# Decoder layers: causal attention, cross-attention, expert mixing, gated recurrence

A Trainium2 kernel in raw Bass, and a series of changes to it. Each change is traced through the code, then its result is given.

The attention part handles `B = 4` sequences in `NG = 4` groups of four heads, with `G = b * NG + g` counting groups; three batches run in a hardware loop on each engine and the last is written out after it. In group `G` the tensor engine interleaves five `s_unit` calls for group `G + 1` with five `t_unit` calls for group `G`, over three two-bank PSUM slots; the vector engine takes row maxima of the first kind and the scalar engine exponentials of the second. Bank 6 carries the stacked keys, queries and maxima on their way to SBUF. Bank 7 carries the value sums: `values` writes them, the scalar engine copies them to `av_sb`, `tokens_first` writes their transpose back, and `divide` reads it and normalises. Every order between engines, and, apart from the tensor engine's accumulating matmuls, between dependent instructions of one engine, comes from semaphores whose counts are written by hand.

## The inputs

The reference program's inputs, by name, type and shape:

~~~text
x: float32 [4, 512, 128]
ctx_1024: float32 [4, 77, 128]
L0_attn_W_dq: float32 [32, 128]
L0_attn_W_uq: float32 [128, 32]
L0_attn_W_dkv: float32 [32, 128]
L0_attn_W_uk: float32 [128, 32]
L0_attn_W_uv: float32 [128, 32]
L0_attn_W_o: float32 [128, 128]
L0_ffn_gate_w1: float32 [128, 128]
L0_ffn_gate_b1: float32 [128]
L0_ffn_gate_w2: float32 [8, 128]
L0_ffn_gate_b2: float32 [8]
L0_ffn_W1: float32 [512, 128]
L0_ffn_b1: float32 [512]
L0_ffn_W2: float32 [128, 512]
L0_ffn_b2: float32 [128]
L0_ffn_TW1: float32 [8, 512, 128]
L0_ffn_Tb1: float32 [8, 512]
L0_ffn_TW2: float32 [8, 128, 512]
L0_ffn_Tb2: float32 [8, 128]
L1_attn_W_in: float32 [512, 128]
L1_attn_conv_w: float32 [256, 1, 4]
L1_attn_conv_b: float32 [256]
L1_attn_W_gates: float32 [512, 256]
L1_attn_b_gates: float32 [512]
L1_attn_forget_base: float32 [256]
L1_attn_W_out: float32 [128, 256]
L1_attn_gamma1: float32 [128]
L1_attn_gamma2: float32 [128]
L1_attn_W_grow: float32 [512, 128]
L1_attn_W_shrink: float32 [128, 256]
L1_xattn_W: float32 [128, 256]
L1_xattn_b: float32 [128]
L1_ffn_router_w: float32 [8, 128]
L1_ffn_router_b: float32 [8]
L1_ffn_w1: float32 [8, 128, 512]
L1_ffn_b1: float32 [8, 512]
L1_ffn_w2: float32 [8, 512, 128]
L1_ffn_b2: float32 [8, 128]
L1_ffn_gamma: float32 [128]
L1_ffn_beta: float32 [128]
~~~

## The kernel

This version passes the check below. Parts that the changes do not touch are left out, as marked.

~~~python
import numpy as np
from contextlib import ExitStack
import concourse.bass as bass
from concourse import mybir
P = 128
B = 4
T = 512
NT = T // P
NH = 16
HS = P // NH
NG = 4
HG = NH // NG
LAT = 32
VW = 32
CTX = 77
NE = 8
FC = 4
HC = 2
KCONV = 4
GW = HG * (T + 384 + 256 + 128)
UNIT = 1024
NU = GW // UNIT
EPS = 1e-5
NEG = -1e30
# ... lines 25 to 27 left out
ALU = mybir.AluOpType
ACT = mybir.ActivationFunctionType
AX = mybir.AxisListType
ATTN_PARTS = [("wdq", LAT, P), ("wuqT", LAT, P), ("wdkv", LAT, P), ("wuk", P, LAT), ("wuv", P, LAT),
              ("woT", P, P), ("ident", P, P), ("mask", P, P), ("kone", P, 1), ("headcol", P, HG)]
SELECTIONS = ("selqh", "selql", "selkh", "selkl")
REST_PARTS = [("gw1T", P, P), ("gb1", P, 1), ("gw2T", P, NE), ("gb2", NE, 1), ("W1T", P, FC * P),
# ... lines 35 to 40 left out
def columns(parts):
    at, out = 0, {}
    for name, rows, width in parts:
        out[name] = (at, rows, width)
        at += width
    return out, at
ATTN_AT, ATTN_W = columns(ATTN_PARTS)
REST_AT, REST_W = columns(REST_PARTS)
def segments(unit):
    width = [512, 384, 256, 128]
    if unit < 2:
        return [(j, 0, 512 * (j % 2), width[0]) for j in (2 * unit, 2 * unit + 1)]
    if unit < 4:
        return [(j, r, 512 * (j % 2) + c, width[r])
                for j in (2 * unit - 4, 2 * unit - 3) for r, c in ((1, 0), (3, 384))]
    return [(j, 2, 256 * j, width[2]) for j in range(HG)]
def slot(kind, g, u):
    return (g * 2 * NU + 2 * u + (kind == "keys")) % 3
def decoder_kernel(nc, x, ctxn, ctxT, attnw, selw, restw, rowsw, tw1, tw2, gb2row, out):
    es = ExitStack()
    with es:
        def sb(name, shape, dt=F32, stack=es):
            return stack.enter_context(nc.sbuf_tensor(name, shape, dt))
# ... lines 64 to 69 left out
        def wa(name):
            c, r, w = ATTN_AT[name]
            return aw[0:r, c:c + w]
        def wr(name):
            c, r, w = REST_AT[name]
            return rw[0:r, c:c + w]
# ... lines 76 to 142 left out
        ps = es.enter_context(nc.psum_tensor("ps", [P, 8, 512], F32))
        def bank(i, n=1):
            return ps[:, i, :] if n == 1 else ps[:, i:i + n, :]
# ... lines 146 to 158 left out
        S = {n: es.enter_context(nc.semaphore(n)) for n in names}
# ... lines 160 to 182 left out
        def _(pool):
            spare = pool.alloc_register("pool_spare")
            def wait_apart(sem, value):
                if isinstance(value, int):
                    pool.wait_ge(sem, value)
                    return
                pool.reg_mov(spare, value)
                value = pool.snap(spare)
                pool.wait_ge(S["pool_const"], 6)
                pool.wait_ge(sem, value)
# ... lines 193 to 200 left out
            def attention_rstd(b):
                wait_apart(S["a_ln_var"], b + 1)
                pool.tensor_scalar(a_vareps[:], a_meanvar[:, :, 1], 1.0, EPS, ALU.mult, ALU.add)\
                    .then_inc(S["a_eps_done"], 1)
                pool.wait_ge(S["a_eps_done"], b + 1)
                pool.tensor_tensor(a_rstd[:], a_vareps[:], halfpow[:, 0:NT], ALU.pow).then_inc(S["a_ln_rstd"], 1)
            def value_operand(b):
                wait_apart(S["v_ready"], b + 1)
                pool.tensor_copy(vx[:].rearrange("p i h d -> p (i h) d")[:, :, 0:HS],
                                 v_all[:].rearrange("p (n d) -> p n d", d=HS)).then_inc(S["vx_ready"], 1)
# ... lines 211 to 221 left out
            def batch(b, last):
                for g in range(NG):
                    for u in range(NU):
                        causal(b * NG + g, g, u)
                        if g == 0 and u == 0 and not last:
                            attention_rstd(b + 1)
                if not last:
                    pool.wait_ge(S["av_psum"], (b + 1) * NG)
                    value_operand(b + 1)
            attention_rstd(0)
# ... lines 232 to 238 left out
            def norm_rstd(k, b, both=False):
# ... lines 240 to 242 left out
                if k == RMS:
                    last = pool.tensor_scalar(vareps[:, b, 0:NT], sumsq[:, b, :], 1.0 / P, 0.0, ALU.mult, ALU.add)
                else:
                    last = pool.tensor_scalar(vareps[:, b, 0:NT], meanvar[:, b, :, 1], 1.0, EPS, ALU.mult, ALU.add)
                if both:
# ... lines 248 to 254 left out
            def hx_side_sum(b):
                pool.wait_ge(S["hx_done"], b + 1)
                pool.tensor_tensor(side[:, b], xs[:, b], y[:, b], ALU.add).then_inc(S["hx_side"], 1)
# ... lines 258 to 262 left out
            for b in range(B):
                if b >= 2:
                    pool.wait_ge(S["res_psum"], B + b - 1)
                for e in range(NE // 2):
                    pool.wait_ge(S["mixed_terms"], b * (NE // 2) + e + 1)
                    if e:
                        pool.wait_ge(S["pool_step"], n_step)
                    last = pool.tensor_tensor(mw2[:, b % 2], wr("W2T") if e == 0 else mw2[:, b % 2],
                                              hid[:, b % 2, e, :], ALU.add)
                    if e < NE // 2 - 1:
# ... lines 273 to 277 left out
            for b in range(B):
                pool.wait_ge(S["gates_sig"], 4 * b + 4)
                pool.wait_ge(S["conv_done"], b + 1)
                pool.tensor_tensor(rec[:, b % 2], hid[:, b % 2, 2:4, :], xc[:, b % 2], ALU.mult)\
                    .then_inc(S["sx_done"], 1)
                if b >= 2:
# ... lines 284 to 308 left out
        def _(act):
            act.wait_ge(S["attnw_loaded"], 16)
            act.activation(ident_b[:], wa("ident"), ACT.Copy).then_inc(S["act_const"], 1)
            act.activation(mask_b[:], wa("mask"), ACT.Copy).then_inc(S["act_const"], 1)
            act.activation(ident_r[:], wa("ident"), ACT.Copy).then_inc(S["act_const"], 1)
            act.wait_ge(S["selw_loaded"], 16)
            for n in range(4):
                act.activation(sel_r[:, n, :, :],
                               probs[:, 0, n * NG * P:(n + 1) * NG * P].rearrange("p (g c) -> p g c", g=NG),
                               ACT.Copy).then_inc(S["act_const"], 1)
            def norm_piece(b, src):
                act.wait_ge(S["a_lnT_psum"], b + 1)
                act.activation(a_xT[:], bank(src), ACT.Copy).then_inc(S["a_lnT_ready"], 1)
            def q_piece(b, src):
                act.wait_ge(S["q_psum"], b + 1)
                act.activation(qk_hi[:, b, 0, :], bank(src), ACT.Copy).then_inc(S["q_hi"], 1)
            def k_piece(b, src):
                act.wait_ge(S["k_psum"], b + 1)
                act.activation(qk_hi[:, b, 1, :], bank(src), ACT.Copy).then_inc(S["k_hi"], 1)
            def v_piece(b, src):
                act.wait_ge(S["v_psum"], b + 1)
                act.activation(v_all[:], bank(src), ACT.Copy).then_inc(S["v_ready"], 1)
            def k_stack(G, g, src):
                act.wait_ge(S["kstack_psum"], G + 1)
                if not (isinstance(G, int) and G == 0):
                    act.wait_ge(S["kmask_ready"], G * HG)
                act.activation(kstack[:], bank(src), ACT.Identity, bias=wa("kone"))\
                   .then_inc(S["kstack_ready"], 1)
            def q_stack(G, g, src):
                act.wait_ge(S["qstack_psum"], G + 1)
                act.activation(qstack[:, g % 2, :], bank(src), ACT.Copy).then_inc(S["qstack_ready"], 1)
            def m_stack(G, g):
                act.wait_ge(S["m_psum"], G + 1)
                act.activation(mstack[:, g % 2, :], bank(6), ACT.Copy).then_inc(S["mstack_ready"], 1)
            norm_piece(0, 6)
            q_piece(0, 0)
            k_piece(0, 1)
            v_piece(0, 2)
            k_stack(0, 0, 3)
            q_stack(0, 0, 4)
            k_stack(1, 1, 5)
            q_stack(1, 1, 7)
            m_stack(0, 0)
            def batch(b, last):
                for g in range(NG):
                    G = b * NG + g
                    for u in range(NU):
                        act.wait_ge(S["e_psum"], G * NU + u + 1)
                        act.activation(probs[:, g % 2, u * UNIT:(u + 1) * UNIT].rearrange("p (a n) -> p a n", a=2),
                                       bank(2 * slot("keys", g, u), 2), ACT.Exp, scale=float(HS) ** -0.5)\
                           .then_inc(S["exp_done"], 1)
                        if not (last and g >= NG - 2):
                            if u == 0:
                                k_stack(G + 2, g, 6)
                            if u == 1:
                                q_stack(G + 2, g, 6)
                        if not last:
                            if (g, u) == (0, 3):
                                norm_piece(b + 1, 6)
                            if (g, u) == (1, 2):
                                q_piece(b + 1, 6)
                            if (g, u) == (1, 3):
                                k_piece(b + 1, 6)
                            if (g, u) == (2, 2):
                                v_piece(b + 1, 6)
                    if not (last and g == NG - 1):
                        m_stack(G + 1, g + 1)
                    act.wait_ge(S["av_psum"], G + 1)
                    act.activation(av_sb[:], bank(7), ACT.Copy).then_inc(S["av_ready"], 1)
            with act.Fori(0, B - 1) as b:
                batch(b, False)
            batch(B - 1, True)
            def norm_T(k, b):
                act.wait_ge(S["lnT_psum"], k * B + b + 1)
                act.activation(xT[:, b, :], bank(4 + b), ACT.Copy).then_inc(S["lnT_ready"], 1)
            act.wait_ge(S["restw_loaded"], 80)
            act.activation(decay[:, 0, :], wr("fb"), ACT.Abs).then_inc(S["act_const"], 1)
            act.wait_ge(S["act_const"], 8)
            act.activation(decay[:, 1, :], decay[:, 0, :], ACT.Exp, scale=-1.0).then_inc(S["act_const"], 1)
            for b in range(B):
                norm_T(XA, b)
            for b in range(B):
                act.wait_ge(S["xa_psum"], b + 1)
                act.activation(gate_g[0:CTX, b % 2, b // 2, :], ps[0:CTX, b, :], ACT.Gelu)\
                   .then_inc(S["xa_gelu"], 1)
            for b in range(B):
                norm_T(FFN, b)
            for b in range(B):
                act.wait_ge(S["gate_psum"], b + 1)
                act.activation(rec[:, b // 2, b % 2, :], bank(b), ACT.Relu, bias=wr("gb1"), accum_out=hsum[:, b:b + 1])\
                   .then_inc(S["gate_sum"], 1)
            def mixed_terms(b):
                act.wait_ge(S["g_ready"], b + 1)
                if b >= 2:
                    act.wait_ge(S["res_psum"], B + b - 1)
                for e in range(NE // 2):
                    act.activation(hid[:, b % 2, e, :], tw2_sb[:, e, :], ACT.Copy, scale=gvec[:, b, e:e + 1])\
                       .then_inc(S["mixed_terms"], 1)
            def hidden(b):
                act.wait_ge(S["mb1_done"], b + 1)
                act.wait_ge(S["mix2_half"], b + 1)
                for f in range(FC):
                    act.wait_ge(S["u_psum"], b * FC + f + 1)
                    act.activation(hid[:, b % 2, f, :], bank(f), ACT.Gelu_apprx_tanh, bias=mb1_c[:, b, f:f + 1])\
                       .then_inc(S["u_ready"], 1)
            mixed_terms(0)
            mixed_terms(1)
            hidden(0)
            for b in range(1, B):
                if b + 1 < B:
                    mixed_terms(b + 1)
                hidden(b)
            for b in range(B):
                norm_T(REC, b)
            def gelu_conv(b):
                if b >= 2:
                    act.wait_ge(S["res_psum"], 2 * B + b - 1)
                act.wait_ge(S["z_psum"], 4 * b + 2)
                act.activation(gate_g[:, b % 2], bank(0, 2), ACT.Gelu).then_inc(S["zg_gelu"], 1)
                for c in range(HC):
                    act.wait_ge(S["z_psum"], 4 * b + 3 + c)
                    act.activation(xc[:, b % 2, c, :], bank(2 + c), ACT.Identity, bias=wr("convb")[:, c:c + 1],
                                   scale=wr("convw")[:, c * KCONV + 3:c * KCONV + 4]).then_inc(S["conv0"], 1)
            def gates(b):
                for n in range(4):
                    act.wait_ge(S["gates_psum"], 4 * b + n + 1)
                    act.activation(hid[:, b % 2, n, :], bank(4 + (4 * b + n) % 3), ACT.Sigmoid,
                                   bias=wr("bg")[:, n:n + 1]).then_inc(S["gates_sig"], 1)
            def decays(b):
                act.wait_ge(S["gates_sig"], 4 * b + 4)
                for c in range(HC):
                    last = act.activation(alpha[:, b % 2, c, :], hid[:, b % 2, c, :], ACT.Exp,
                                          scale=ndecay[:, c:c + 1])
                last.then_inc(S["alpha_done"], 1)
                act.wait_ge(S["alpha_done"], b + 1)
                act.activation(beta[:, b % 2], alpha[:, b % 2], ACT.Square).then_inc(S["act_const"], 1)
            def input_scale(b):
                act.wait_ge(S["act_const"], 10 + b)
                act.activation(beta[:, b % 2], beta[:, b % 2], ACT.Sqrt, scale=-1.0, bias=sqrt_bias[:])\
                   .then_inc(S["beta_done"], 1)
            act.wait_ge(S["dve_const"], REC_CONST)
# ... lines 450 to 471 left out
            for b in range(B):
                for f in range(FC):
                    act.wait_ge(S["h_psum"], b * FC + f + 1)
                    if b >= 2 and f == 0:
                        act.wait_ge(S["res_psum"], 5 * B + b - 1)
                    act.activation(hid[:, b % 2, f, :], bank(f), ACT.Relu, bias=wr("mb1")[:, f:f + 1])\
                       .then_inc(S["h_ready"], 1)
        @block.vector
        def _(dve):
            spare = dve.alloc_register("vector_spare")
            def attention_stats(b):
                for i in range(NT):
                    last = dve.bn_stats(a_stats[:, i, :], xs[:, b, i, :])
                last.then_inc(S["a_stats_done"], 1)
                if isinstance(b, int):
                    dve.wait_ge(S["a_stats_done"], b + 1)
                else:
                    dve.reg_mov(spare, b + 1)
                    done = dve.snap(spare)
                    dve.wait_ge(S["fold_copied"], 6)
                    dve.wait_ge(S["a_stats_done"], done)
                for i in range(NT):
                    last = dve.bn_aggr(a_meanvar[:, i, :], a_stats[:, i, :])
                last.then_inc(S["a_ln_var"], 1)
            def attention_norm(b):
                dve.wait_ge(S["a_ln_rstd"], b + 1)
                if not isinstance(b, int):
                    dve.wait_ge(S["a_lnT_psum"], b)
                for i in range(NT):
                    dve.tensor_scalar(a_xn[:, i, :], xs[:, b, i, :], a_meanvar[:, i, 0:1], a_rstd[:, i:i + 1],
                                      ALU.subtract, ALU.mult).then_inc(S["a_ln_norm"], 1)
            def low_part(b, n, src):
                dve.wait_ge(S["qk"[n] + "_hi"], b + 1)
                dve.tensor_tensor(qk_lo[:, b, n, :], bank(src), qk_hi[:, b, n, :].bitcast(F32), ALU.subtract)\
                   .then_inc(S["qk"[n] + "_lo"], 1)
            def head_keys(G, g):
                dve.wait_ge(S["kstack_ready"], G + 1)
                if not (isinstance(G, int) and G < 2):
                    dve.wait_ge(S["e_psum"], (G - 1) * NU)
                for j in range(HG):
                    dve.tensor_scalar(km[:, (g % 2) * HG + j, :], kstack[:], wa("headcol")[:, j:j + 1],
                                      None, ALU.mult).then_inc(S["kmask_ready"], 1)
            def maxima(G, g, u, at):
                dve.wait_ge(S["s_psum"], G * NU + u + 1)
                s = bank(2 * at, 2)
                neg = negmax[:, g % 2, :, :].rearrange("p i (j r) -> p i j r", j=HG)
                if u < 2:
                    last = dve.tensor_reduce(neg[:, 3, 2 * u:2 * u + 2, 24], s, AX.X, ALU.max, negate=True)
                elif u < 4:
                    j = 2 * u - 4
                    dve.tensor_reduce(neg[:, 2, j:j + 2, 24], s[:, :, 0:384], AX.X, ALU.max, negate=True)
                    last = dve.tensor_reduce(neg[:, 0, j:j + 2, 24], s[:, :, 384:512], AX.X, ALU.max, negate=True)
                else:
                    last = dve.tensor_reduce(neg[:, 1, :, 24], s.rearrange("p a (h n) -> p (a h) n", h=2),
                                             AX.X, ALU.max, negate=True)
                last.then_inc(S["max_done"], 1)
            def divide(b, g):
                dve.wait_ge(S["avT_psum"], b * NG + g + 1)
                v = bank(7).rearrange("p (i j r) -> p (i j) r", i=NT, j=HG)
                dve.reciprocal(rden[:], v[:, :, HS]).then_inc(S["av_den"], 1)
                dve.wait_ge(S["av_den"], b * NG + g + 1)
                for i in range(NT):
                    last = dve.tensor_tensor(
                        y[:, b, i, g * HG * HS:(g + 1) * HG * HS].rearrange("p (j d) -> p j d", j=HG),
                        v[:, i * HG:(i + 1) * HG, 0:HS],
                        rden[:, i * HG:(i + 1) * HG].unsqueeze(2).broadcast_to([P, HG, HS]), ALU.mult)
                last.then_inc(S["av_norm"], 1)
            dve.wait_ge(S["x_loaded"], 16)
            attention_stats(0)
            for n, (dst, r) in enumerate(((fold_a, P), (wq_T, P), (fold_b, LAT), (fold_c, LAT), (wk_T, P), (wv_T, P))):
                dve.wait_ge(S["fold_psum"], n + 1)
                dve.tensor_copy(dst if n in (0, 2, 3) else dst[:], ps[0:r, n, 0:P]).then_inc(S["fold_copied"], 1)
            attention_norm(0)
            dve.wait_ge(S["xs_loaded"], 16 * (B - 1))
            dve.wait_ge(S["pool_const"], 6)
            low_part(0, 0, 0)
            low_part(0, 1, 1)
            dve.tensor_copy(flag[:], ones[:, 0:1]).then_inc(S["av_norm"], 1)
            head_keys(0, 0)
            head_keys(1, 1)
            for u in range(NU):
                maxima(0, 0, u, u % 3)
            def batch(b, last):
                for g in range(NG):
                    G = b * NG + g
                    for u in range(NU):
                        if not (last and g == NG - 1):
                            maxima(G + 1, g + 1, u, slot("queries", g, u))
                        if g > 0 and u == 0:
                            divide(b, g - 1)
                        if not last:
                            if (g, u) == (0, 0):
                                attention_stats(b + 1)
                            if (g, u) == (0, 2):
                                attention_norm(b + 1)
                            if (g, u) == (1, 2):
                                low_part(b + 1, 0, 6)
                            if (g, u) == (1, 3):
                                low_part(b + 1, 1, 6)
                    if not (last and g >= NG - 2):
                        head_keys(G + 2, g)
                divide(b, NG - 1)
            with dve.Fori(0, B - 1) as b:
                batch(b, False)
            batch(B - 1, True)
            dve.wait_ge(S["restw_loaded"], 80)
            dve.wait_ge(S["act_const"], 9)
            n_const = 0
            def const(ins):
                nonlocal n_const
                ins.then_inc(S["dve_const"], 1)
                n_const += 1
                dve.wait_ge(S["dve_const"], n_const)
            e, d2, z, z2, acc = (decay[:, n, :] for n in (1, 2, 3, 4, 5))
            const(dve.tensor_scalar(d2, e, 2.0, None, ALU.add))
            const(dve.reciprocal(d2, d2))
            const(dve.tensor_tensor(z, e, d2, ALU.mult))
            const(dve.tensor_tensor(z2, z, z, ALU.mult))
            const(dve.tensor_scalar(acc, z2, 1.0 / 19, None, ALU.mult))
            for k in range(17, 1, -2):
                const(dve.scalar_tensor_tensor(acc, acc, 1.0 / k, z2, ALU.add, ALU.mult))
            const(dve.scalar_tensor_tensor(acc, acc, 1.0, z, ALU.add, ALU.mult))
            const(dve.tensor_scalar(decay[:, 6, :], wr("fb"), 0.0, -8.0, ALU.max, ALU.mult))
            const(dve.scalar_tensor_tensor(ndecay[:], acc, -16.0, decay[:, 6, :], ALU.mult, ALU.add))
            const(dve.tensor_scalar(wr("winT"), wr("winT"), wr("gamma1"), None, ALU.mult))
            const(dve.tensor_scalar(wr("growT"), wr("growT"), wr("gamma2"), None, ALU.mult))
            assert n_const == REC_CONST, n_const
            n_step = 0
            def step(ins):
                nonlocal n_step
                ins.then_inc(S["dve_step"], 1)
                n_step += 1
            def steps_done():
                dve.wait_ge(S["dve_step"], n_step)
# ... lines 606 to 621 left out
            def residual(b, product, n, base):
                dve.wait_ge(S["res_psum"], product * B + b + 1)
                dve.tensor_tensor(xs[:, b], bank(4 + b).rearrange("p (i c) -> p i c", i=NT), base, ALU.add)\
                   .then_inc(S["res_done"], 1)
                dve.wait_ge(S["res_done"], n * B + b + 1)
# ... lines 627 to 652 left out
            for b in range(B):
                dve.wait_ge(S["gate_sum"], b + 1)
                dve.tensor_scalar(hsum_b[:, b, :], ones[:], hsum[:, b:b + 1], 1.0 / T, ALU.mult, ALU.mult)\
                   .then_inc(S["gate_bcast"], 1)
            tb1 = wr("Tb1").rearrange("p (f e) -> p f e", f=FC)
            dve.wait_ge(S["pool_const"], 7)
            def gate_vector(b):
                dve.wait_ge(S["g_psum"], b + 1)
                dve.tensor_tensor(gvec[:, b, :], ps[:, b, 0:NE], gb2_sb[:], ALU.add)
                dve.tensor_scalar(g9[0:NE, b, :], ps[0:NE, b, P:2 * P], wr("gb2"), None, ALU.add)\
                   .then_inc(S["g_ready"], 1)
            def mixed_bias(b):
# ... lines 665 to 670 left out
                steps_done()
                dve.tensor_tensor(mb1_c[:, b, :], mb1_s[:, b, :], wr("b1"), ALU.add).then_inc(S["mb1_done"], 1)
            def mix_first(b):
                if b >= 2:
                    dve.wait_ge(S["u_psum"], FC * (b - 1))
                for e in range(NE):
                    last = dve.scalar_tensor_tensor(mw1[:, b % 2], tw1_sb[:, e, :], gvec[:, b, e:e + 1],
                                                    wr("W1T") if e == 0 else mw1[:, b % 2], ALU.mult, ALU.add)
                    if e < NE - 1:
                        step(last)
                        steps_done()
                last.then_inc(S["mix1_done"], 1)
# ... lines 683 to 740 left out
            def scaled(b):
                dve.wait_ge(S["ln_rstd"], RMS * B + b + 1)
                for i in range(NT):
                    dve.tensor_scalar(xn[:, b, i, :], y[:, b, i, :], rstd[:, b, i:i + 1], None, ALU.mult)\
                       .then_inc(S["ln_norm"], 1)
# ... lines 746 to 758 left out
            for b in range(B):
                dve.wait_ge(S["mg_gelu"], b + 1)
                dve.wait_ge(S["grow_psum"], 4 * b + 4)
                if b >= 2:
                    dve.wait_ge(S["res_psum"], 3 * B + b - 1)
                dve.tensor_tensor(rec[:, b % 2], bank(2, 2), gate_g[:, b % 2], ALU.mult).then_inc(S["mm_done"], 1)
            for b in range(B + 1):
                if b < B:
# ... lines 767 to 794 left out
        def _(pe):
            pe.wait_ge(S["attnw_loaded"], 16)
            def fold(n, lhsT, rhs, r, after):
                if after:
                    pe.wait_ge(S["fold_copied"], after)
                pe.matmul(ps[0:r, n, 0:P], lhsT, rhs, start=True, stop=True).then_inc(S["fold_psum"], 1)
# ... lines 801 to 806 left out
            def norm_piece(b, dst):
                for i in range(NT):
                    pe.wait_ge(S["a_ln_norm"], b * NT + i + 1)
                    last = pe.transpose(bank(dst)[:, i * P:(i + 1) * P], a_xn[:, i, :], wa("ident"))
                last.then_inc(S["a_lnT_psum"], 1)
            def q_piece(b, dst):
                pe.wait_ge(S["a_lnT_ready"], b + 1)
                pe.matmul(bank(dst), wq_T[:], a_xT[:], start=True, stop=True).then_inc(S["q_psum"], 1)
            def k_piece(b, dst):
                pe.matmul(bank(dst), wk_T[:], a_xT[:], start=True, stop=True).then_inc(S["k_psum"], 1)
            def v_piece(b, dst):
                for i in range(NT):
                    last = pe.matmul(bank(dst)[:, i * P:(i + 1) * P], a_xT[:, i * P:(i + 1) * P], wv_T[:],
                                     start=True, stop=True)
                last.then_inc(S["v_psum"], 1)
            def k_stack(b, g, dst):
                pe.wait_ge(S["k_lo"], b + 1)
                pe.matmul(bank(dst), sel_r[:, 2, g, :], qk_hi[:, b, 1, :], start=True, stop=False)
                pe.matmul(bank(dst), sel_r[:, 3, g, :], qk_lo[:, b, 1, :], start=False, stop=True)\
                  .then_inc(S["kstack_psum"], 1)
            def q_parts(b, g, dst, stop):
                pe.matmul(bank(dst), sel_r[:, 0, g, :], qk_hi[:, b, 0, :], start=True, stop=False)
                return pe.matmul(bank(dst), sel_r[:, 1, g, :], qk_lo[:, b, 0, :], start=False, stop=stop)
            def q_stack(b, g, dst):
                q_parts(b, g, dst, True).then_inc(S["qstack_psum"], 1)
            def s_unit(G, g, u, at):
                s = bank(2 * at, 2).rearrange("p a n -> p (a n)")
                for j, rank, c, w in segments(u):
                    i = NT - 1 - rank
                    if u < 2:
                        pe.wait_ge(S["kmask_ready"], G * HG + j + 1)
                    pe.matmul(s[:, c:c + w], qstack[:, g % 2, i * P:(i + 1) * P], km[:, (g % 2) * HG + j, 0:w],
                              start=True, stop=False)
                    last = pe.matmul(s[:, c + w - P:c + w], ident_b[:], mask_b[:], start=False, stop=True)
                last.then_inc(S["s_psum"], 1)
            def t_unit(g, u, at):
                s = bank(2 * at, 2).rearrange("p a n -> p (a n)")
                for j, i, c, w in segments(u):
                    last = pe.matmul(s[:, c:c + w], km[:, (g % 2) * HG + j, i * P:(i + 1) * P],
                                     mstack[:, g % 2, T - w:T], start=True, stop=True)
                last.then_inc(S["e_psum"], 1)
            def max_rows(b, g, G):
                pe.wait_ge(S["max_done"], (G + 1) * NU)
                q_parts(b, g, 6, False)
                for i in range(NT):
                    last = pe.matmul(bank(6)[:, i * P:(i + 1) * P], negmax[:, g % 2, i, :], ident_r[:],
                                     start=False, stop=(i == NT - 1))
                last.then_inc(S["m_psum"], 1)
            def values(b, g, G):
                pe.wait_ge(S["av_norm"], G + 1)
                if g == 0:
                    pe.wait_ge(S["vx_ready"], b + 1)
                for i, units in ((0, (0, 1)), (1, (2, 3)), (3, (2, 3)), (2, (4,))):
                    pe.wait_ge(S["sel_done"], G * NU + units[-1] + 1)
                    for j in range(HG):
                        u, c, w = next((u, c, w) for u in units for jj, r, c, w in segments(u) if jj == j and r == i)
                        last = pe.matmul(ps[j * VW:(j + 1) * VW, 7, T - w:T], vx[:, i, g * HG + j, :],
                                         probs[:, g % 2, u * UNIT + c:u * UNIT + c + w],
                                         start=(i == 0), stop=(i == 2), tile_position=(0, j * VW))
                last.then_inc(S["av_psum"], 1)
            def tokens_first(G):
                pe.wait_ge(S["av_ready"], G + 1)
                for i in range(NT):
                    last = pe.transpose(bank(7)[:, i * P:(i + 1) * P], av_sb[:, i * P:(i + 1) * P], wa("ident"))
                last.then_inc(S["avT_psum"], 1)
            norm_piece(0, 6)
            pe.wait_ge(S["fold_copied"], 6)
            q_piece(0, 0)
            k_piece(0, 1)
            v_piece(0, 2)
            pe.wait_ge(S["act_const"], 7)
            pe.wait_ge(S["q_lo"], 1)
            k_stack(0, 0, 3)
            q_stack(0, 0, 4)
            k_stack(0, 1, 5)
            q_stack(0, 1, 7)
            pe.wait_ge(S["v_ready"], 1)
            pe.wait_ge(S["kstack_ready"], 2)
            pe.wait_ge(S["qstack_ready"], 1)
            for u in range(NU):
                if u >= 3:
                    pe.wait_ge(S["max_done"], u - 2)
                s_unit(0, 0, u, u % 3)
            max_rows(0, 0, 0)
            def batch(b, last):
                for g in range(NG):
                    G = b * NG + g
                    nb, ng = (b, g + 1) if g + 1 < NG else (b + 1, 0)
                    ab, ag = (b, g + 2) if g + 2 < NG else (b + 1, g + 2 - NG)
                    has_next = not (last and g == NG - 1)
                    has_after = not (last and g >= NG - 2)
                    if has_next:
                        pe.wait_ge(S["qstack_ready"], G + 2)
                    for u in range(NU):
                        for kind in ("queries", "keys"):
                            n = g * 2 * NU + 2 * u + (kind == "keys")
                            if not has_next and kind == "queries":
                                continue
                            if not has_next and u > 0:
                                if u >= 3:
                                    pe.wait_ge(S["exp_done"], G * NU + u - 2)
                            elif n < 3:
                                pe.wait_ge(S["max_done"], (G + 1) * NU)
                            elif (n - 3) % 2 == 0:
                                m = n - 3
                                pe.wait_ge(S["max_done"], (b * NG + m // (2 * NU) + 1) * NU + m % (2 * NU) // 2 + 1)
                            else:
                                m = n - 3
                                pe.wait_ge(S["exp_done"], (b * NG + m // (2 * NU)) * NU + m % (2 * NU) // 2 + 1)
                            if kind == "keys" and u == 0:
                                if g > 0:
                                    tokens_first(G - 1)
                                pe.wait_ge(S["mstack_ready"], G + 1)
                            if kind == "keys":
                                t_unit(g, u, slot(kind, g, u))
                            else:
                                s_unit(G + 1, g + 1, u, slot(kind, g, u))
                        if has_after and u == 0:
                            k_stack(ab, ag, 6)
                        if has_after and u == 1:
                            pe.wait_ge(S["kstack_ready"], G + 3)
                            q_stack(ab, ag, 6)
                        if not last:
                            if (g, u) == (0, 3):
                                pe.wait_ge(S["qstack_ready"], G + 3)
                                norm_piece(b + 1, 6)
                            if (g, u) == (1, 2):
                                pe.wait_ge(S["qstack_ready"], G + 3)
                                q_piece(b + 1, 6)
                            if (g, u) == (1, 3):
                                pe.wait_ge(S["q_lo"], b + 2)
                                k_piece(b + 1, 6)
                            if (g, u) == (2, 2):
                                pe.wait_ge(S["qstack_ready"], G + 3)
                                v_piece(b + 1, 6)
                    if has_next:
                        if has_after:
                            pe.wait_ge(S["qstack_ready"], G + 3)
                        if not last and g == 0:
                            pe.wait_ge(S["a_lnT_ready"], b + 2)
                        if not last and g == 1:
                            pe.wait_ge(S["k_lo"], b + 2)
                        if not last and g == 2:
                            pe.wait_ge(S["v_ready"], b + 2)
                        max_rows(nb, ng, G + 1)
                    values(b, g, G)
                    if g == NG - 1:
                        tokens_first(G)
            with pe.Fori(0, B - 1) as b:
                batch(b, False)
            batch(B - 1, True)
            def norm_T(k, b):
                for i in range(NT):
                    pe.wait_ge(S["ln_norm"], (k * B + b) * NT + i + 1)
                    last = pe.transpose(bank(4 + b)[:, i * P:(i + 1) * P], xn[:, b, i, :], wa("ident"))
                last.then_inc(S["lnT_psum"], 1)
            def natural(dst, terms):
                for i in range(NT):
                    these = terms(slice(i * P, (i + 1) * P))
                    for m, (lhsT, rhs) in enumerate(these):
                        last = pe.matmul(bank(dst)[:, i * P:(i + 1) * P], lhsT, rhs,
                                         start=(m == 0), stop=(m == len(these) - 1))
                last.then_inc(S["res_psum"], 1)
            pe.wait_ge(S["csum_ready"], 1)
            for b in range(B):
                pe.matmul(bank(0)[:, b * P:(b + 1) * P], csum_b[:, b, :], wr("x2T"), start=True, stop=False)
                last = pe.matmul(bank(0)[:, b * P:(b + 1) * P], ones[0:1, :], wr("xb"), start=False, stop=True)
            last.then_inc(S["p2_psum"], 1)
            for b in range(B):
                norm_T(XA, b)
            pe.wait_ge(S["p2_ready"], 1)
            for b in range(B):
                pe.wait_ge(S["lnT_ready"], XA * B + b + 1)
                pe.matmul(ps[0:CTX, b, :], ctxT_sb[:, b, :], xT[:, b, :], start=True, stop=True)\
                  .then_inc(S["xa_psum"], 1)
            for b in range(B):
                pe.wait_ge(S["xa_prod"], b + 1)
                natural(4 + b, lambda t: [(xc[0:CTX, b % 2, b // 2, t], ctxn_sb[:, b, :])])
            for b in range(B):
                norm_T(FFN, b)
            for b in range(B):
                pe.wait_ge(S["lnT_ready"], FFN * B + b + 1)
                pe.matmul(bank(b), wr("gw1T"), xT[:, b, :], start=True, stop=True).then_inc(S["gate_psum"], 1)
            for b in range(B):
                pe.wait_ge(S["gate_bcast"], b + 1)
                pe.matmul(ps[:, b, 0:NE], hsum_b[:, b, :], wr("gw2T"), start=True, stop=True)
                pe.matmul(ps[0:NE, b, P:2 * P], wr("gw2T"), hsum_b[:, b, :], start=True, stop=True)\
                  .then_inc(S["g_psum"], 1)
            def ffn_product(b):
                pe.wait_ge(S["mix2_done"], b + 1)
                pe.wait_ge(S["u_ready"], FC * (b + 1))
                natural(4 + b, lambda t: [(hid[:, b % 2, f, t], mw2[:, b % 2, f * P:(f + 1) * P])
                                          for f in range(FC)] + [(g9[:, b, :], wr("tb2x"))])
            pe.wait_ge(S["g_ready"], B)
            for b in range(B):
# ... lines 1002 to 1008 left out
            for b in range(B):
                norm_T(REC, b)
            wg = wr("wgT").rearrange("p (c n) -> p c n", c=HC)
            def inputs(b):
                pe.wait_ge(S["lnT_ready"], REC * B + b + 1)
                if b == 0:
                    pe.wait_ge(S["u_ready"], FC * B)
                for n in range(4):
                    if b and n == 0:
                        pe.wait_ge(S["zg_gelu"], b)
                    if b and n == 2:
                        pe.wait_ge(S["conv_done"], b)
                    pe.matmul(bank(n), wr("winT")[:, n * P:(n + 1) * P], xT[:, b, :], start=True, stop=True)\
                      .then_inc(S["z_psum"], 1)
            def gates(b):
# ... lines 1024 to 1032 left out
            def recurrent_product(b):
                pe.wait_ge(S["hm_done"], b + 1)
                if b:
                    pe.wait_ge(S["hx_done"], b)
                natural(7, lambda t: [(rec[:, b % 2, c, t], wr("woutT")[:, c * P:(c + 1) * P]) for c in range(HC)])
            inputs(0)
            inputs(1)
# ... lines 1040 to 1051 left out
            def shrink_product(b):
                pe.wait_ge(S["mm_done"], b + 1)
                natural(4 + b, lambda t: [(rec[:, b % 2, c, t], wr("shrinkT")[:, c * P:(c + 1) * P])
                                          for c in range(HC)])
            for b in range(B):
                pe.wait_ge(S["lnT_ready"], RMS * B + b + 1)
                for n in range(4):
                    if b and n == 0:
                        pe.wait_ge(S["mg_gelu"], b)
                    if b and n == 2:
                        pe.wait_ge(S["mm_done"], b)
                    pe.matmul(bank(n), wr("growT")[:, n * P:(n + 1) * P], xT[:, b, :], start=True, stop=True)\
                      .then_inc(S["grow_psum"], 1)
                if b:
# ... lines 1066 to 1069 left out
            for b in range(B):
                pe.wait_ge(S["lnT_ready"], XA2 * B + b + 1)
                natural(4 + b, lambda t: [(xT[:, b, t], wr("x1T"))])
            for b in range(B):
                norm_T(EXPERT, b)
            def expert_product(b):
                pe.wait_ge(S["h_ready"], FC * (b + 1))
                natural(4 + b, lambda t: [(hid[:, b % 2, f, t], wr("m2")[:, f * P:(f + 1) * P])
                                          for f in range(FC)])
            for b in range(B):
# ... lines 1080 to 1088 left out
REC_CONST = 18
def kernel(**inputs):
# ... lines 1091 to 1094 left out
    def chunked(w):
        n = w.shape[0] // P
        return w.reshape(n, P, w.shape[1]).transpose(1, 0, 2).reshape(P, -1)
    def per_chunk(v):
        return v.reshape(-1, P).T
# ... lines 1100 to 1129 left out
    }
    def packed(parts, at, width, values):
        m = _np.zeros((P, width), _np.float32)
        for name, r, w in parts:
            c = at[name][0]
            assert values[name].shape == (r, w), (name, values[name].shape)
            m[0:r, c:c + w] = values[name]
        return m
# ... lines 1138 to 1150 left out
    for name, v in arrays.items():
        v = _np.ascontiguousarray(v)
        sent["in_" + name] = v
        args.append(nc.dram_tensor("in_" + name, v.shape, mybir.dt.from_np(v.dtype), kind="ExternalInput").ap())
    args.append(nc.dram_tensor("out_0", (B, T, P), F32, kind="ExternalOutput").ap())
# ... lines 1156 to 1159 left out
~~~

## The check

Each version is built for the chip and then run in the instruction-level simulator with its race detector on. The run must end, and the outputs must be finite and agree with the reference within bounds. A version can fail by a data race (a PSUM bank conflict among them), a semaphore race, a deadlock, NaN or inf, wrong values, a read of memory that it has not written, or a refusal by the build. The simulator fills memory that was never written with NaN and refuses most reads of bytes that still belong to an earlier tile.

## Change 1, to the kernel above

~~~diff
--- before.py
+++ after.py
@@ -570,7 +570,7 @@
                                 low_part(b + 1, 1, 6)
                     if not (last and g >= NG - 2):
                         head_keys(G + 2, g)
-                divide(b, NG - 1)
+                    divide(b, g)
             with dve.Fori(0, B - 1) as b:
                 batch(b, False)
             batch(B - 1, True)
~~~

The vector engine's `divide` call after the group loop becomes `divide(b, g)` at the end of every group, and the call `divide(b, g - 1)` at `u == 0` stays. Two things are to be checked: whether `values`, waiting for `av_norm` at `G + 1`, overwrites bank 7 only after every earlier `divide` has read it, and whether each `av_den` wait covers the `reciprocal` into `rden` just before it.

The `tensor_copy` into `flag` raises `av_norm` to 1, and every `divide` adds 1. With `b = 0` the vector queue now holds `divide(0, 0)` at the end of group 0 and again at `g = 1`, `u == 0`. `values` for `G = 1` waits for 2, which the first call supplies, so the count does not cover the second call's reads of bank 7.

`av_den` is 1 after the first call's `reciprocal`. The second call waits for `avT_psum` at 1 and `av_den` at 1, both already reached. Its `reciprocal` therefore writes `rden` with nothing ordering it behind the four `tensor_tensor` of the first call that read `rden`: their increment goes to `av_norm`, awaited in `values`, and `maxima(2, 2, 0)` in between waits only for `s_psum`. This write is a data race.

The uncovered read of `rden` comes one step later in the same call. `divide(0, 1)` also finds `av_den` at its 2 too early; the Trainium skill's VectorE page says such a same-engine read can be stale.

Verdict: it fails with a data race.

Result: the version failed with a data race.

~~~text
RaceCondition: Single-core race (core 0)
WRITE(rden) without proper synchronization with prior op READ(rden) which is DVE instruction #61, but this WRITE is only synchronized with DVE instructions through #60.
Prior Instruction I-1272 : DVE TensorTensor out=[dt.float32@y_set:R[DVE_tmp_1277][[2048, 128], [1, 32]]] in=[dt.float32@ps_set+3584:[[4096, 128], [32, 4], [1, 8]], dt.float32@rden_set:[[16, 128], [1, 4], [0, 8]]] op=AluOpType.mult 
Current Instruction I-1309 : DVE Reciprocal wait:S[avT_psum]>=R[DVE_tmp_1188] out=[dt.float32@rden_set:[[16, 128], [1, 16]]] in=[dt.float32@ps_set+3592:[[4096, 128], [32, 16]]]  update:S[av_den]++1
~~~

## Change 2, to the kernel above

~~~diff
--- before.py
+++ after.py
@@ -371,10 +371,10 @@
                                 k_piece(b + 1, 6)
                             if (g, u) == (2, 2):
                                 v_piece(b + 1, 6)
+                    act.wait_ge(S["av_psum"], G + 1)
+                    act.activation(av_sb[:], bank(7), ACT.Copy).then_inc(S["av_ready"], 1)
                     if not (last and g == NG - 1):
                         m_stack(G + 1, g + 1)
-                    act.wait_ge(S["av_psum"], G + 1)
-                    act.activation(av_sb[:], bank(7), ACT.Copy).then_inc(S["av_ready"], 1)
             with act.Fori(0, B - 1) as b:
                 batch(b, False)
             batch(B - 1, True)
@@ -395,7 +395,7 @@
                 norm_T(FFN, b)
             for b in range(B):
                 act.wait_ge(S["gate_psum"], b + 1)
-                act.activation(rec[:, b // 2, b % 2, :], bank(b), ACT.Relu, bias=wr("gb1"), accum_out=hsum[:, b:b + 1])\
+                act.activation(rec[:, 0, 0, :], bank(b), ACT.Relu, bias=wr("gb1"), accum_out=hsum[:, b:b + 1])\
                    .then_inc(S["gate_sum"], 1)
             def mixed_terms(b):
                 act.wait_ge(S["g_ready"], b + 1)
@@ -557,8 +557,6 @@
                     for u in range(NU):
                         if not (last and g == NG - 1):
                             maxima(G + 1, g + 1, u, slot("queries", g, u))
-                        if g > 0 and u == 0:
-                            divide(b, g - 1)
                         if not last:
                             if (g, u) == (0, 0):
                                 attention_stats(b + 1)
@@ -570,7 +568,7 @@
                                 low_part(b + 1, 1, 6)
                     if not (last and g >= NG - 2):
                         head_keys(G + 2, g)
-                divide(b, NG - 1)
+                    divide(b, g)
             with dve.Fori(0, B - 1) as b:
                 batch(b, False)
             batch(B - 1, True)
@@ -895,6 +893,7 @@
                     ab, ag = (b, g + 2) if g + 2 < NG else (b + 1, g + 2 - NG)
                     has_next = not (last and g == NG - 1)
                     has_after = not (last and g >= NG - 2)
+                    pe.wait_ge(S["mstack_ready"], G + 1)
                     if has_next:
                         pe.wait_ge(S["qstack_ready"], G + 2)
                     for u in range(NU):
@@ -913,10 +912,6 @@
                             else:
                                 m = n - 3
                                 pe.wait_ge(S["exp_done"], (b * NG + m // (2 * NU)) * NU + m % (2 * NU) // 2 + 1)
-                            if kind == "keys" and u == 0:
-                                if g > 0:
-                                    tokens_first(G - 1)
-                                pe.wait_ge(S["mstack_ready"], G + 1)
                             if kind == "keys":
                                 t_unit(g, u, slot(kind, g, u))
                             else:
@@ -939,6 +934,8 @@
                             if (g, u) == (2, 2):
                                 pe.wait_ge(S["qstack_ready"], G + 3)
                                 v_piece(b + 1, 6)
+                    values(b, g, G)
+                    tokens_first(G)
                     if has_next:
                         if has_after:
                             pe.wait_ge(S["qstack_ready"], G + 3)
@@ -949,9 +946,6 @@
                         if not last and g == 2:
                             pe.wait_ge(S["v_ready"], b + 2)
                         max_rows(nb, ng, G + 1)
-                    values(b, g, G)
-                    if g == NG - 1:
-                        tokens_first(G)
             with pe.Fori(0, B - 1) as b:
                 batch(b, False)
             batch(B - 1, True)
~~~

Each group now issues `values`, the `av_sb` copy and `tokens_first` before the next `max_rows` and `m_stack`, `divide` closes the vector engine's group, and the four gate Relus write `rec[:, 0, 0, :]`. Two things are to be checked: whether the engines' waits on `av_psum`, `avT_psum` and `m_psum` form no cycle, and whether the Relu writes to that one slice are ordered among themselves and never needed later.

In group `G` the tensor engine issues `values`, `tokens_first(G)`, then `max_rows` for `G + 1`. The scalar engine waits for `av_psum` at `G + 1`, copies bank 7, and only then waits for `m_psum` at `G + 2`. The vector engine issues all `maxima` of `G + 1`, giving `max_done` the `(G + 2) * NU` that `max_rows` needs, before `divide(b, g)` waits for `avT_psum`. These orders agree, so no cycle forms.

The four Relus write the same 512 columns, `rec[:, 0, 0, :]`. Each is preceded only by `act.wait_ge(S["gate_psum"], b + 1)`. The matmul that raises `gate_psum` to 2 waits for `lnT_ready` at `FFN * B + 2`, an increment of the second `norm_T` copy, which stands before all four Relus. The Relus' own `gate_sum` is awaited by the vector engine, not on this path. So the second Relu's write is not ordered behind the first one's: a write-write race on `rec`.

The sums leave through `accum_out` into separate columns of `hsum`, and the scalar queue is strict FIFO, so a chip's gate sums would not suffer; the check's ordering rule is what breaks.

Verdict: it fails with a data race.

Result: the version failed with a data race.

~~~text
RaceCondition: Single-core race (core 0)
WRITE(rec) without proper synchronization with prior op WRITE(rec) which is Activation instruction #182, but this WRITE is only synchronized with Activation instructions through #179.
Prior Instruction I-891 : ACT Activation wait:S[gate_psum]>=1 out=[dt.float32@rec_set:[[2048, 128], [1, 512]], dt.float32@hsum_set:[[4, 128], [1, 1]]] in=[dt.float32@ps_set:[[4096, 128], [1, 512]], dt.float32@rw_set+128:[[5316, 128], [1, 1]], 1, 0] func=ActivationFunctionType.Relu  update:S[gate_sum]++1
Current Instruction I-893 : ACT Activation wait:S[gate_psum]>=2 out=[dt.float32@rec_set:[[2048, 128], [1, 512]], dt.float32@hsum_set+1:[[4, 128], [1, 1]]] in=[dt.float32@ps_set+512:[[4096, 128], [1, 512]], dt.float32@rw_set+128:[[5316, 128], [1, 1]], 1, 0] func=ActivationFunctionType.Relu  update:S[gate_sum]++1
~~~

## Change 3, to the kernel above

~~~diff
--- before.py
+++ after.py
@@ -371,10 +371,10 @@
                                 k_piece(b + 1, 6)
                             if (g, u) == (2, 2):
                                 v_piece(b + 1, 6)
+                    act.wait_ge(S["av_psum"], G + 1)
+                    act.activation(av_sb[:], bank(7), ACT.Copy).then_inc(S["av_ready"], 1)
                     if not (last and g == NG - 1):
                         m_stack(G + 1, g + 1)
-                    act.wait_ge(S["av_psum"], G + 1)
-                    act.activation(av_sb[:], bank(7), ACT.Copy).then_inc(S["av_ready"], 1)
             with act.Fori(0, B - 1) as b:
                 batch(b, False)
             batch(B - 1, True)
@@ -557,8 +557,6 @@
                     for u in range(NU):
                         if not (last and g == NG - 1):
                             maxima(G + 1, g + 1, u, slot("queries", g, u))
-                        if g > 0 and u == 0:
-                            divide(b, g - 1)
                         if not last:
                             if (g, u) == (0, 0):
                                 attention_stats(b + 1)
@@ -570,7 +568,7 @@
                                 low_part(b + 1, 1, 6)
                     if not (last and g >= NG - 2):
                         head_keys(G + 2, g)
-                divide(b, NG - 1)
+                    divide(b, g)
             with dve.Fori(0, B - 1) as b:
                 batch(b, False)
             batch(B - 1, True)
@@ -895,6 +893,7 @@
                     ab, ag = (b, g + 2) if g + 2 < NG else (b + 1, g + 2 - NG)
                     has_next = not (last and g == NG - 1)
                     has_after = not (last and g >= NG - 2)
+                    pe.wait_ge(S["mstack_ready"], G + 1)
                     if has_next:
                         pe.wait_ge(S["qstack_ready"], G + 2)
                     for u in range(NU):
@@ -913,10 +912,6 @@
                             else:
                                 m = n - 3
                                 pe.wait_ge(S["exp_done"], (b * NG + m // (2 * NU)) * NU + m % (2 * NU) // 2 + 1)
-                            if kind == "keys" and u == 0:
-                                if g > 0:
-                                    tokens_first(G - 1)
-                                pe.wait_ge(S["mstack_ready"], G + 1)
                             if kind == "keys":
                                 t_unit(g, u, slot(kind, g, u))
                             else:
@@ -939,6 +934,8 @@
                             if (g, u) == (2, 2):
                                 pe.wait_ge(S["qstack_ready"], G + 3)
                                 v_piece(b + 1, 6)
+                    values(b, g, G)
+                    tokens_first(G)
                     if has_next:
                         if has_after:
                             pe.wait_ge(S["qstack_ready"], G + 3)
@@ -949,9 +946,6 @@
                         if not last and g == 2:
                             pe.wait_ge(S["v_ready"], b + 2)
                         max_rows(nb, ng, G + 1)
-                    values(b, g, G)
-                    if g == NG - 1:
-                        tokens_first(G)
             with pe.Fori(0, B - 1) as b:
                 batch(b, False)
             batch(B - 1, True)
~~~

Each group now issues `values`, the `av_sb` copy and `tokens_first` ahead of `max_rows` and `m_stack`, `divide` closes the vector engine's group, and `mstack_ready` is awaited at the group's top. Two things are to be checked: whether the tensor, scalar and vector engines meet their waits in compatible orders, and whether `av_norm` at `G + 1` still shows that bank 7 is free for `values`.

In group `G` the tensor engine issues its units, `values`, `tokens_first(G)`, then `max_rows` for `G + 1`. The scalar engine issues five exponentials, the bank 7 copy behind `av_psum` at `G + 1`, then `m_stack(G + 1, g + 1)` behind `m_psum`. Each awaited line stands ahead of its waiter's next need: `values`, copy, `tokens_first`, `max_rows`, `m_stack`. The vector engine issues five `maxima`, `head_keys(G + 2, g)`, then `divide(b, g)`. `max_rows` needs `max_done` at `(G + 2) * NU`, complete before that `divide`; `s_unit` needs masked keys of `G + 1`, made one group earlier. The wait at the top asks for `m_stack` of `G`, fed by the previous group's `max_rows`, and keeps `k_stack` off bank 6 until it has been read.

`av_norm` starts at 1 from `flag`, and each group adds exactly one. At `G + 1`, groups 0 to `G - 1` are divided. Within a group `av_ready` separates the copy from the transposes, and `avT_psum` separates the transposes from `divide`. `values` therefore finds bank 7 read out.

Verdict: it passes the check.

Result: the version passed the check.

## Change 4, on top of change 3

~~~diff
--- before.py
+++ after.py
@@ -946,6 +946,9 @@
                         if not last and g == 2:
                             pe.wait_ge(S["v_ready"], b + 2)
                         max_rows(nb, ng, G + 1)
+                    values(b, g, G)
+                    if g == NG - 1:
+                        tokens_first(G)
             with pe.Fori(0, B - 1) as b:
                 batch(b, False)
             batch(B - 1, True)
~~~

The tensor engine gets a `values(b, g, G)` call after `max_rows`, plus `tokens_first(G)` in the last group, while the calls before `max_rows` stay. Two things are to be checked: whether `av_psum` at `G + 1` still tells the scalar engine that group `G` is complete in bank 7, and whether nothing writes bank 7 between `tokens_first(G)` and the reads of `divide(b, g)`.

`values` ends in `last.then_inc(S["av_psum"], 1)` and now runs twice per group, so `av_psum` is 2 when group 0 ends. The scalar engine's copy for `G = 1` waits for exactly 2, so it no longer waits for group 1's sums. That fault is met second: the copy stands behind five exponentials of group 1, and unit 1's `t_unit` there waits for `max_done` at 11, a `maxima` issued after `divide(0, 0)`.

In group 0 the tensor engine issues `values`, `tokens_first(0)`, `max_rows`, then `values` again. `tokens_first(0)` raises `avT_psum` to 1, all that the `reciprocal` of `divide(0, 0)` awaits. The second `values` asks for `av_norm` at 1, already given by `flag`; `divide(0, 0)` would make it 2. Its `sel_done` counts were met by the first call.

So the second call's matmuls write bank 7, in four strips of 32 partitions, while the `reciprocal` of `divide(0, 0)` reads that bank on all 128, with no semaphore between them. The Trainium skill's PSUM page says the hardware does not arbitrate this; the sums also overwrite the transposes `divide` needs.

Verdict: it fails with a data race.

Result: the version failed with a data race.

~~~text
PsumBankConflict: PSUM bank conflict (core 0): DVE READ(ps) and the earlier PE WRITE(ps) both use PSUM bank 7, partitions 0-31, and nothing orders them: the earlier instruction is PE instruction #149 and engine DVE is only synchronized with PE instructions through #138. Two engines may not access one 2048-byte PSUM bank within the same 32-partition quadrant at the same time, reads included and whether or not their bytes overlap (here partitions 0-31 on PE and 0-127 on DVE): the bank is one single-ported RAM per partition and the hardware does not arbitrate. On trn2 the NEFF runs to completion and NRT reports TRAINIUM_NC_ERROR_TYPE_PSUM_COLLISION (NRT_EXEC_COMPLETED_WITH_ERR, code 1004), a colliding read can return corrupted data and a colliding Activation or DVE write is mostly dropped; measured for every pairing of a PE write, an Activation read or write and a DVE read or write in one block, clean across quadrants and across banks. Order the two with a semaphore wait, or put them on different banks. (neuron-cc's scheduler fences such pairs, in a pass concourse does not run; Tile serializes the accesses to each PSUM bank.)
[cut]
~~~

## Change 5, to the kernel above

~~~diff
--- before.py
+++ after.py
@@ -557,8 +557,6 @@
                     for u in range(NU):
                         if not (last and g == NG - 1):
                             maxima(G + 1, g + 1, u, slot("queries", g, u))
-                        if g > 0 and u == 0:
-                            divide(b, g - 1)
                         if not last:
                             if (g, u) == (0, 0):
                                 attention_stats(b + 1)
@@ -570,7 +568,7 @@
                                 low_part(b + 1, 1, 6)
                     if not (last and g >= NG - 2):
                         head_keys(G + 2, g)
-                divide(b, NG - 1)
+                    divide(b, g)
             with dve.Fori(0, B - 1) as b:
                 batch(b, False)
             batch(B - 1, True)
~~~

The vector engine now calls `divide(b, g)` at the end of each group instead of one group later, and the other engines keep their order. Two things are to be checked: whether the tensor engine reaches `tokens_first(G)` without needing vector work issued after that `divide`, and whether the `av_norm` count that `values` awaits still shows bank 7 read out for the previous group.

For `g < 3`, `tokens_first(G)` stands in the next group at `u == 0`, after that group's first `s_unit` where there is one. The largest `max_done` awaited on the way is `(G + 2) * NU`, from `max_rows` and from the "keys" turn (`m = 10 * g + 8`). Those are the `maxima` of `G + 1`, issued in group `g` ahead of `divide(b, g)`. The `s_unit` needs `kmask_ready` up to `(G + 2) * HG + 2`, from `head_keys(G + 2, g)`, which also stands above `divide`. `attention_norm` and both `low_part` calls fall at `u` 2 or 3 of their groups, also earlier. `av_ready` at `G + 1` follows `values`, which of the divisions needs only those before `G`. For `g == 3`, `tokens_first(G)` closes its own group.

`flag` gives `av_norm` 1, and each group still adds exactly one. At `G + 1`, the divisions of groups 0 to `G - 1` have ended. `tokens_first` writes bank 7 only after `av_ready`, and `divide` reads it only after `avT_psum`, so `values` overwrites it only once it is read out.

Verdict: it passes the check.

Result: the version passed the check.

## Change 6, to the kernel above

~~~diff
--- before.py
+++ after.py
@@ -895,6 +895,7 @@
                     ab, ag = (b, g + 2) if g + 2 < NG else (b + 1, g + 2 - NG)
                     has_next = not (last and g == NG - 1)
                     has_after = not (last and g >= NG - 2)
+                    pe.wait_ge(S["mstack_ready"], G + 1)
                     if has_next:
                         pe.wait_ge(S["qstack_ready"], G + 2)
                     for u in range(NU):
~~~

The tensor engine gets a wait for `mstack_ready` at `G + 1` at the top of each group, and the later wait before `t_unit` stays. Two things are to be checked: whether the `max_rows` that feeds `m_stack` for group `G` is issued before that group's top, and whether the scalar engine reaches that `m_stack` without awaiting tensor work placed after the new wait.

`max_rows(0, 0, 0)` stands ahead of the loop, and `max_rows(nb, ng, G + 1)` stands at the end of group `G` whenever `has_next` holds. So the `max_rows` for any `G` is on the tensor queue before the top of group `G`, the written-out last group included.

`m_stack(0, 0)` also precedes the loop. For later `G`, `m_stack` stands in the scalar engine's group `G - 1`, after five exponentials and the `k_stack` and `q_stack` of `G + 1`, and ahead of the copy that awaits `values`. The tensor work it needs, namely `e_psum` at `G * NU`, both stacks, the pieces for the next batch and `m_psum` at `G + 1`, belongs to group `G - 1` or earlier. `max_rows` needs `max_done` at `(G + 1) * NU`; a `divide` between those `maxima` needs `tokens_first(G - 2)`, issued in group `G - 1`. `k_stack` needs `kmask_ready` at `(G + 1) * HG`, from `head_keys` two groups back. The first tensor work behind the new wait is group `G`'s own, which `m_stack` does not await. The count only rises, so the later wait for the same value passes.

Verdict: it passes the check.

Result: the version passed the check.
